# A change to a kernel

A Trainium2 kernel in Tile for eight cores. Each change is traced through the code before it is run; then its result is given, and at the end why.

## The inputs

From the reference program:

~~~python
kernel_name = 'mk_prb_d1_jaxref_r8_77c25b'
~~~

The reference program's inputs, by name, type and shape, before any split over the cores:

~~~text
L0_attn_source: bfloat16 [32, 256, 128]
L0_attn_Wq: bfloat16 [16, 128, 64]
L0_attn_bq: bfloat16 [16, 64]
L0_attn_Wk: bfloat16 [16, 128, 64]
L0_attn_bk: bfloat16 [16, 64]
L0_attn_Wv: bfloat16 [16, 128, 64]
L0_attn_bv: bfloat16 [16, 64]
L0_attn_Wc: bfloat16 [1024, 128]
L0_attn_bc: bfloat16 [128]
L0_ffn_gate_w: bfloat16 [8, 128]
L0_ffn_gate_b: bfloat16 [8]
L0_ffn_w1: bfloat16 [8, 256, 128]
L0_ffn_b1: bfloat16 [8, 256]
L0_ffn_w3: bfloat16 [8, 256, 128]
L0_ffn_b3: bfloat16 [8, 256]
L0_ffn_w2: bfloat16 [8, 128, 128]
L0_ffn_b2: bfloat16 [8, 128]
L0_ffn_sw1: bfloat16 [256, 128]
L0_ffn_sb1: bfloat16 [256]
L0_ffn_sw3: bfloat16 [256, 128]
L0_ffn_sb3: bfloat16 [256]
L0_ffn_sw2: bfloat16 [128, 128]
L0_ffn_sb2: bfloat16 [128]
~~~

## The kernel

This version passes the check below.

~~~python
from concourse import bass, mybir
from concourse.libnrt import PhysicalAddress, fabric_of
F32 = mybir.dt.float32
BF = mybir.dt.bfloat16
I16 = mybir.dt.int16
I32 = mybir.dt.int32
U32 = mybir.dt.uint32
U16 = mybir.dt.uint16
A = mybir.ActivationFunctionType
Op = mybir.AluOpType
AX = mybir.AxisListType
ET = mybir.EngineType
NODE = 128
NB = 23
NH = 192
LAST = 4
NS = 3
def input_shard_spec():
    return {"L0_attn_source": (("core_a", "core_b", "hbm"), None, None)}
def _targets():
    phys_of = {}
    for phys in range(NODE):
        phys_of[PhysicalAddress.from_phys(phys).to_logical()] = phys
    return phys_of
def kernel(tc, ins, outs):
    nc = tc.nc
    PE, DVE, ACT, POOL, SP = nc.tensor, nc.vector, nc.scalar, nc.gpsimd, nc.sync
    g = {k.replace("L0_attn_", "").replace("L0_ffn_", "f_"): v for k, v in ins.items()}
    out = outs[0]
    with (
        tc.sbuf_pool(name="const", bufs=1) as cp,
        tc.sbuf_pool(name="work", bufs=3) as wp,
        tc.psum_pool(name="accp", bufs=1) as ap_,
        tc.psum_pool(name="ps", bufs=6) as pp,
        tc.tile_pool(name="dram", bufs=1, space=bass.MemoryType.DRAM) as dp,
    ):
        def ps(dt=F32):
            return pp.tile([128, 512 if dt == F32 else 1024], dt, name="ps", tag="ps")
        region = tc.manual_schedule(engines={ET.Pool})
        region.__enter__()
        epst = cp.tile([128, 1], F32, name="epst")
        DVE.memset(epst[:], 1e-5)
        scr = cp.tile([128, 1], F32, name="scr")
        sd = cp.tile([128, 8], F32, name="sd")
        ACT.activation(scr[:], epst[:], A.Sqrt)
        warm = cp.tile([128, 512], BF, name="warm")
        DVE.memset(warm[:], 1.0)
        X = cp.tile([128, 4, 2, 128], BF, name="X")
        Xsrc = g["source"][:, :, :].rearrange("b (p i) d -> p b i d", i=2)
        Wr = {w: cp.tile([128, 16, 64], BF, name=w + "r") for w in ("Wk", "Wq", "Wv")}
        Wt = {w: cp.tile([128, 16, 64], BF, name=w + "t") for w in ("Wk", "Wq", "Wv")}
        br = {}
        def wload(w, hh):
            SP.dma_start(out=Wr[w][:, 8 * hh:8 * hh + 8], in_=g[w][8 * hh:8 * hh + 8].rearrange("h d k -> d h k"))
        def bload(w):
            br[w] = cp.tile([1, 16, 64], BF, name="b" + w)
            ACT.dma_start(out=br[w][:], in_=g["b" + w[1]][:, :].unsqueeze(0))
        SP.dma_start(out=X[:, 0:2], in_=Xsrc[:, 0:2])
        ACT.dma_start(out=X[:, 2:4], in_=Xsrc[:, 2:4])
        wload("Wk", 0)
        bload("Wk")
        wload("Wq", 0)
        gwn = cp.tile([8, 128], BF, name="gwn")
        ACT.dma_start(out=gwn[:], in_=g["f_gate_w"][:, :])
        gbB = cp.tile([128, 8], BF, name="gbB")
        ACT.dma_start(out=gbB[:], in_=g["f_gate_b"][:].partition_broadcast(128))
        bload("Wv")
        wload("Wv", 0)
        wload("Wk", 1)
        wload("Wq", 1)
        wload("Wv", 1)
        Wc = cp.tile([128, 8, 128], BF, name="Wcs")
        SP.dma_start(out=Wc[:], in_=g["Wc"][:, :].rearrange("(p q) d -> q p d", q=128))
        wn = {}
        for nm in ("w1", "w3"):
            W = cp.tile([128, 9, 2, 128], BF, name=nm + "n")
            SP.dma_start(out=W[:, 0:8], in_=g["f_" + nm][:, :, :].rearrange("e (f two) d -> f e two d", two=2))
            SP.dma_start(out=W[:, 8], in_=g["f_s" + nm][:, :].rearrange("(f two) d -> f two d", two=2))
            b = cp.tile([128, 9, 2], BF, name=nm + "b")
            bn = nm.replace("w", "b")
            with nc.allow_non_contiguous_dma(reason="small"):
                SP.dma_start(out=b[:, 0:8], in_=g["f_" + bn][:, :].rearrange("e (f two) -> f e two", two=2))
                SP.dma_start(out=b[:, 8], in_=g["f_s" + bn][:].rearrange("(f two) -> f two", two=2))
            wn[nm] = (W, b)
        w2n = cp.tile([128, 9, 128], BF, name="w2n")
        SP.dma_start(out=w2n[:, 0:8], in_=g["f_w2"][:, :, :].rearrange("e d f -> d e f"))
        SP.dma_start(out=w2n[:, 8], in_=g["f_sw2"][:, :])
        brow = cp.tile([10, 128], BF, name="brow")
        SP.dma_start(out=brow[0:8], in_=g["f_b2"][:, :])
        SP.dma_start(out=brow[8:9], in_=g["bc"][:].unsqueeze(0))
        SP.dma_start(out=brow[9:10], in_=g["f_sb2"][:].unsqueeze(0))
        I128 = cp.tile([128, 128], BF, name="I128")
        POOL.memset(I128[:], 1.0)
        POOL.affine_select(out=I128[:], in_=I128[:], pattern=[[1, 128]], base=0, channel_multiplier=-1,
                           compare_op=Op.is_equal, fill=0.0)
        Wd = cp.tile([128, 128], BF, name="Wd")
        POOL.affine_select(out=Wd[:], in_=I128[:], pattern=[[0, 128]], base=127, channel_multiplier=-1, compare_op=Op.is_gt, fill=-1.0)
        POOL.memset(Wd[:, 127:128], 0.0)
        e127 = cp.tile([1, 128], BF, name="e127")
        POOL.memset(e127[:], 0.0)
        POOL.memset(e127[:, 127:128], 1.0)
        M1 = cp.tile([128, 2, 32], BF, name="M1")
        M2 = cp.tile([128, 2, 32], BF, name="M2")
        L1 = cp.tile([128, 2, 64], BF, name="L1")
        L2 = cp.tile([128, 2, 64], BF, name="L2")
        POOL.memset(M2[:], 0.0)
        POOL.memset(L1[:], 0.0)
        POOL.memset(L2[:], 0.0)
        for hh in (0, 64):
            h = slice(hh, hh + 64)
            POOL.affine_select(out=M2[h], in_=M2[h], pattern=[[1, 2], [2, 32]], base=0, channel_multiplier=-1,
                               compare_op=Op.is_ge, fill=-1e30)
            POOL.affine_select(out=L1[h], in_=L1[h], pattern=[[1, 2], [2, 64]], base=0, channel_multiplier=-1,
                               compare_op=Op.not_equal, fill=1.0)
            POOL.affine_select(out=L2[h], in_=L2[h], pattern=[[1, 2], [2, 64]], base=-64, channel_multiplier=-1,
                               compare_op=Op.not_equal, fill=1.0)
        POOL.tensor_copy(M1[:], M2[:])
        for hh in (0, 64):
            POOL.memset(M1[hh:hh + 1], -1e30)
            POOL.memset(L1[hh:hh + 1, :, 0:32], 0.0)
            POOL.memset(L1[hh:hh + 1, :, 32:64], 1.0)
        for _ in range(5):
            PE.matmul(ps()[:], lhsT=warm[:, 0:128], rhs=warm[:], start=True, stop=True)
        ioi = cp.tile([128, NH], I32, name="ioi")
        ioh = cp.tile([128, 128], BF, name="ioh")
        io = cp.tile([128, 24], F32, name="io")
        U = cp.tile([128, 128], BF, name="U")
        tri = cp.tile([128, 8, 8], F32, name="tri")
        H8 = cp.tile([128, 8], F32, name="H8")
        Self = cp.tile([128, 128], F32, name="Self")
        pcol = cp.tile([128, 1], I32, name="pcol")
        pf = cp.tile([128, 1], F32, name="pf")
        def dispatch_consts():
            POOL.iota(ioi[:], pattern=[[1, NH]], base=0, channel_multiplier=0)
            POOL.tensor_copy(io[:], ioi[:, 0:24])
            POOL.tensor_copy(ioh[:], ioi[:, 0:128])
            POOL.memset(U[:], 1.0)
            POOL.affine_select(out=U[:], in_=U[:], pattern=[[1, 128]], base=0, channel_multiplier=-1, compare_op=Op.is_gt, fill=0.0)
            POOL.memset(tri[:], 1.0)
            POOL.affine_select(out=tri[:], in_=tri[:], pattern=[[1, 8], [-1, 8]], base=0, channel_multiplier=0, compare_op=Op.is_gt, fill=0.0)
            POOL.memset(H8[:], 1.0)
            POOL.affine_select(out=H8[:], in_=H8[:], pattern=[[-16, 8]], base=0, channel_multiplier=1, compare_op=Op.is_ge, fill=0.0)
            POOL.affine_select(out=H8[:], in_=H8[:], pattern=[[16, 8]], base=15, channel_multiplier=-1, compare_op=Op.is_ge, fill=0.0)
            POOL.iota(pcol[:], pattern=[[0, 1]], base=0, channel_multiplier=1)
            POOL.tensor_copy(pf[:], pcol[:])
        iot = cp.tile([128, 1024], I16, name="iot")
        zero = cp.tile([128, 256], BF, name="zero")
        def late_consts():
            POOL.memset(Self[:], 0.0)
            for h in range(8):
                POOL.affine_select(out=Self[:], in_=Self[:], pattern=[[0, 8], [-1, 16]], base=-16 * h, channel_multiplier=1, compare_op=Op.not_equal, fill=1.0)
            POOL.iota(iot[:], pattern=[[1, 1024]], base=0, channel_multiplier=0)
        acc = ap_.tile([128, 8, 128], F32, name="acc")
        st = cp.tile([128, 8, 6], F32, name="st")
        mv = cp.tile([128, 8, 2], F32, name="mv")
        rstd = cp.tile([128, 8], F32, name="rstd")
        Xt = X[:].rearrange("p b i d -> p (b i) d")
        xnA = cp.tile([128, 8, 128], BF, name="xnA")
        cw = cp.tile([128, 8, 10], BF, name="cw")
        cwT = cp.tile([10, 8, 128], BF, name="cwT")
        blk = cp.tile([1, 24], I32, name="blk")
        tokidx = cp.tile([128, NH], U16, name="tokidx")
        xs = cp.tile([128, 16 * NH], BF, name="xs")
        tok = cp.tile([128, 24], F32, name="tok")
        VAL = cp.tile([128, 16, 4, 24], BF, name="VAL")
        xT = cp.tile([128, 8, 128], BF, name="xT")
        LO = cp.tile([128, 16, 128], BF, name="LO")
        tab = cp.tile([128, 4, 24], F32, name="tab")
        rowu = cp.tile([128, 24], U32, name="rowu")
        def bc8(ap):
            return ap.to_broadcast([128, 8, 8])
        def biases():
            for t in range(8):
                PE.matmul(acc[:, t], lhsT=cwT[:, t], rhs=brow[:], start=False, stop=False, skip_group_check=True)
        def gate():
            gT = cp.tile([128, 9], BF, name="gT")
            for q in range(2):
                pt = ps(BF)
                for t in range(4):
                    PE.transpose(pt[:, t * 128:(t + 1) * 128], Xt[:, 4 * q + t], I128[:])
                ACT.copy(xT[:, 4 * q:4 * q + 4].rearrange("d t p -> d (t p)"), pt[:, 0:512])
            yield
            pt = ps(BF)
            PE.transpose(pt[:, 0:8], gwn[:], I128[0:8, 0:8])
            DVE.memset(gT[:, 8:9], 1.0)
            DVE.tensor_copy(gT[:, 0:8], pt[:, 0:8])
            pg = ps()
            for t in range(8):
                PE.matmul(pg[:, t * 9:(t + 1) * 9], lhsT=xT[:, t], rhs=gT[:], start=True, stop=True)
            PE.matmul(pg[:, 128:136], lhsT=warm[:, 0:128], rhs=gT[:, 0:8], start=True, stop=True)
            yield
            lg = cp.tile([128, 8, 8], F32, name="lg")
            csum = cp.tile([128, 8], F32, name="csum")
            DVE.tensor_copy(csum[:], pg[:, 128:136])
            mc = cp.tile([128, 8, 8], F32, name="mc")
            DVE.tensor_tensor(mc[:], bc8(mv[:, :, 0:1]), bc8(csum[:].unsqueeze(1)), Op.mult)
            DVE.tensor_tensor(lg[:], pg[:, 0:72].rearrange("p (t e) -> p t e", e=9)[:, :, 0:8], mc[:], Op.subtract)
            DVE.tensor_tensor(lg[:], lg[:], bc8(rstd[:].unsqueeze(2)), Op.mult)
            m8 = cp.tile([128, 8], F32, name="m8")
            DVE.reduce_max(m8[:], lg[:], axis=AX.X)
            DVE.tensor_tensor(lg[:], lg[:], bc8(m8[:].unsqueeze(2)), Op.subtract)
            ex = cp.tile([128, 8, 8], F32, name="ex")
            ACT.activation(ex[:], lg[:], A.Exp)
            yield
            s8 = cp.tile([128, 8], F32, name="s8")
            DVE.reduce_sum(s8[:], ex[:], axis=AX.X)
            DVE.reciprocal(s8[:], s8[:])
            DVE.tensor_tensor(ex[:], ex[:], bc8(s8[:].unsqueeze(2)), Op.mult)
            bia = cp.tile([128, 8, 8], F32, name="bia")
            DVE.tensor_tensor(bia[:], ex[:], bc8(gbB[:].unsqueeze(1)), Op.add)
            top = cp.tile([128, 8, 8], F32, name="top")
            ti = cp.tile([128, 8, 8], U32, name="ti")
            for t in range(8):
                DVE.max(top[:, t], bia[:, t])
            for t in range(8):
                DVE.max_index(ti[:, t], top[:, t], bia[:, t])
            tf = cp.tile([128, 8, 2], F32, name="tf")
            DVE.tensor_copy(tf[:], ti[:, :, 0:2])
            oh = cp.tile([128, 2, 8, 8], F32, name="oh")
            for c in range(2):
                DVE.tensor_tensor(oh[:, c], bc8(tf[:, :, c:c + 1]), bc8(io[:, 0:8].unsqueeze(1)), Op.is_equal)
            mkb = cp.tile([128, 9, 8], BF, name="mkb")
            DVE.memset(mkb[:, 8], 0.0)
            DVE.tensor_tensor(mkb[:, 0:8], oh[:, 0], oh[:, 1], Op.add)
            yield
            pk = ps()
            PE.matmul(pk[:, 0:72], lhsT=U[:], rhs=mkb[:].rearrange("p t e -> p (t e)"), start=True, stop=False)
            for d in range(1, 9):
                PE.matmul(pk[:, 8 * d:72], lhsT=warm[:, 0:128], rhs=mkb[:, 0:9 - d].rearrange("p t e -> p (t e)"), start=False, stop=(d == 8))
            tmp = cp.tile([128, 2, 8, 8], F32, name="tmp")
            cwc = cp.tile([128, 2, 8], F32, name="cwc")
            exB = ex[:].unsqueeze(1).to_broadcast([128, 2, 8, 8])
            DVE.tensor_tensor(tmp[:], oh[:], exB, Op.mult)
            DVE.reduce_sum(cwc[:], tmp[:], axis=AX.X)
            DVE.memset(cw[:], 1.0)
            DVE.tensor_tensor(cw[:, :, 0:8], ex[:], mkb[:, 0:8], Op.mult)
            pkS = cp.tile([128, 72], F32, name="pkS")
            DVE.tensor_copy(pkS[:], pk[:, 0:72])
            nbi = cp.tile([128, 8], I32, name="nbi")
            DVE.tensor_scalar(nbi[:], pkS[:, 64:72], 127.0, None, Op.add)
            DVE.tensor_scalar(nbi[:], nbi[:], 7, None, Op.logical_shift_right)
            nbf = cp.tile([128, 8], F32, name="nbf")
            DVE.tensor_copy(nbf[:], nbi[:])
            t88 = cp.tile([128, 8, 8], F32, name="t88")
            base = cp.tile([128, 8], F32, name="base")
            DVE.tensor_tensor(t88[:], tri[:], bc8(nbf[:].unsqueeze(1)), Op.mult)
            DVE.reduce_sum(base[:], t88[:], axis=AX.X)
            incl = cp.tile([128, 8], F32, name="incl")
            DVE.tensor_tensor(incl, base[:], nbf[:], Op.add)
            bcmp = cp.tile([1, 24, 8], F32, name="bcmp")
            DVE.tensor_tensor(bcmp[:], incl[0:1].unsqueeze(1).to_broadcast([1, 24, 8]), io[0:1].unsqueeze(2).to_broadcast([1, 24, 8]), Op.is_le)
            bef = cp.tile([1, 24], F32, name="bef")
            DVE.reduce_sum(bef[:], bcmp[:], axis=AX.X)
            DVE.tensor_scalar(blk[:], bef[:], 7.0, None, Op.min)
            base128 = cp.tile([128, 8], F32, name="base128")
            DVE.tensor_scalar(base128[:], base[:], 128.0, None, Op.mult)
            pos = cp.tile([128, 8, 8], F32, name="pos")
            DVE.tensor_tensor(pos[:], pkS[:, 0:64].rearrange("p (t e) -> p t e", e=8), bc8(base128[:].unsqueeze(1)), Op.add)
            DVE.tensor_tensor(tmp[:], oh[:], pos[:].unsqueeze(1).to_broadcast([128, 2, 8, 8]), Op.mult)
            slot = cp.tile([128, 2, 8], F32, name="slot")
            DVE.reduce_sum(slot[:], tmp[:], axis=AX.X)
            si = cp.tile([128, 2, 16], I32, name="si")
            sif = si[:].rearrange("p a x -> p (a x)")
            DVE.tensor_copy(sif[:, 0:16], slot[:].rearrange("p c t -> p (c t)"))
            DVE.tensor_scalar(sif[:, 16:32], sif[:, 0:16], 7, None, Op.logical_shift_right)
            DVE.tensor_scalar(sif[:, 0:16], sif[:, 0:16], 127, None, Op.bitwise_and)
            lohi = cp.tile([128, 2, 16], BF, name="lohi")
            DVE.tensor_copy(lohi[:], si[:])
            one = VAL[:, :, 2]
            DVE.tensor_tensor(one, lohi[:, 1].unsqueeze(2).to_broadcast([128, 16, 24]), io[:].unsqueeze(1).to_broadcast([128, 16, 24]), Op.is_equal)
            POOL.tensor_scalar(VAL[:, :, 0], one, pf[:], None, Op.mult)
            POOL.tensor_tensor(VAL[:, :, 1], one, io[:, 0:16].unsqueeze(2).to_broadcast([128, 16, 24]), Op.mult)
            POOL.tensor_tensor(VAL[:, :, 3], one, cwc[:].rearrange("p c t -> p (c t)").unsqueeze(2).to_broadcast([128, 16, 24]), Op.mult)
            for q in range(2):
                DVE.tensor_tensor(LO[:, 8 * q:8 * q + 8], lohi[:, 0, 8 * q:8 * q + 8].unsqueeze(2).to_broadcast([128, 8, 128]),
                                  ioh[:].unsqueeze(1).to_broadcast([128, 8, 128]), Op.is_equal)
            yield
            pi = ps()
            for q in range(16):
                PE.matmul(pi[:, 0:96], lhsT=LO[:, q], rhs=VAL[:, q].rearrange("p v b -> p (v b)"), start=(q == 0), stop=(q == 15))
            DVE.tensor_copy(tab[:].rearrange("p v b -> p (v b)"), pi[:, 0:96])
            v1i = cp.tile([128, 24], I32, name="v1i")
            DVE.tensor_copy(v1i[:], tab[:, 1])
            DVE.tensor_scalar(v1i[:], v1i[:], 7, None, Op.bitwise_and)
            v1f = cp.tile([128, 24], F32, name="v1f")
            DVE.tensor_copy(v1f[:], v1i[:])
            DVE.scalar_tensor_tensor(tok[:], v1f[:], 128.0, tab[:, 0], Op.mult, Op.add)
            R8 = cp.tile([128, 24, 8], F32, name="R8")
            DVE.tensor_tensor(R8[:], tok[:].unsqueeze(2).to_broadcast([128, 24, 8]), H8[:].unsqueeze(1).to_broadcast([128, 24, 8]), Op.mult)
            yield
            pj = ps()
            PE.matmul(pj[:, 0:NH], lhsT=Self[:], rhs=R8[:].rearrange("p x h -> p (x h)"), start=True, stop=True)
            DVE.tensor_copy(tokidx[:], pj[:, 0:NH])
            rowf = cp.tile([128, 24], F32, name="rowf")
            DVE.scalar_tensor_tensor(rowf[:], tab[:, 0], 16.0, tab[:, 1], Op.mult, Op.add)
            inv = cp.tile([128, 24], F32, name="inv")
            DVE.tensor_scalar(inv[:], tab[:, 2], -4096.0, 4096.0, Op.mult, Op.add)
            DVE.tensor_tensor(rowu[:], rowf[:], inv[:], Op.add)
            for q in range(3):
                POOL.indirect_copy(xs[:, 1008 * q:1008 * q + 1020], xnA[:].rearrange("d t p -> d (t p)"), tokidx[:, 63 * q:63 * q + 64],
                                   i_know_this_is_slow=True)
                yield
            pt = ps(BF)
            for t in range(8):
                PE.transpose(pt[0:10, t * 128:(t + 1) * 128], cw[:, t], I128[:])
            DVE.tensor_copy(cwT[:].rearrange("e t p -> e (t p)"), pt[0:10])
            yield
            biases()
        xn = cp.tile([128, 8, 128], BF, name="xn")
        xnJ = cp.tile([128, 4, 2, 2, 64], BF, name="xnJ")
        def norm():
            for t in range(8):
                DVE.bn_stats(st[:, t], Xt[:, t])
            for t in range(8):
                DVE.bn_aggr(mv[:, t], st[:, t])
            ACT.activation(sd[:], mv[:, :, 1], A.Sqrt, bias=epst[:])
            DVE.reciprocal(rstd[:], sd[:])
        def scaled(t0, t1):
            for t in range(t0, t1):
                DVE.tensor_scalar(xn[:, t], Xt[:, t], mv[:, t, 0:1], rstd[:, t:t + 1], Op.subtract, Op.mult)
            DVE.memset(xn[:, t0:t1, 127:128], 1.0)
        def xtrans(hb):
            pt = ps(BF)
            for t in range(4):
                PE.transpose(pt[:, t * 128:(t + 1) * 128], xn[:, 4 * hb + t], I128[:])
            return pt
        def xevac(hb, pt):
            DVE.tensor_copy(xnJ[:, 2 * hb:2 * hb + 2].rearrange("d b j i q -> d b i j q"),
                            pt[:, 0:512].rearrange("d (b i j q) -> d b i j q", b=2, i=2, j=2))
        def wprep(w, hh):
            t = ps()
            PE.matmul(t[:], lhsT=Wd[:], rhs=Wr[w][:, 8 * hh:8 * hh + 8], start=True, stop=(w == "Wq"))
            if w != "Wq":
                PE.matmul(t[:], lhsT=e127[:], rhs=br[w][:, 8 * hh:8 * hh + 8], start=False, stop=True)
            ACT.copy(Wt[w][:, 8 * hh:8 * hh + 8].rearrange("d h k -> d (h k)"), t[:])
        gt = gate()
        def seed():
            for hb in range(2):
                PE.matmul(acc[:, 4 * hb:4 * hb + 4], lhsT=I128[:], rhs=X[:, 2 * hb:2 * hb + 2], start=True, stop=False,
                          skip_group_check=True)
        QTs, KTs, Es, HTs = {}, {}, {}, {}
        AGAIN = -1
        cur = [None]
        def two(p):
            return bass.ds(cur[0] * 2, 2) if p == AGAIN else slice(2 * p, 2 * p + 2)
        xnJf = xnJ[:].rearrange("d b j i q -> d (b j i q)")
        def kproj(p, half=range(2)):
            if 0 in half:
                KTs[p] = wp.tile([128, 4, 2, 2, 64], BF, name="KT", bufs=2)
            for hb in half:
                t = ps()
                PE.matmul(t[:], lhsT=Wt["Wk"][:, two(p)], rhs=xnJf[:, 512 * hb:512 * hb + 512], start=True, stop=True)
                DVE.tensor_copy(KTs[p][:, 2 * hb:2 * hb + 2].rearrange("d b j i q -> d (b j i q)"), t[:])
        def qproj(p, half=range(2)):
            if 0 in half:
                QTs[p] = wp.tile([128, 4, 2, 2, 64], BF, name="QT", bufs=2)
            for hb in half:
                t = ps()
                PE.matmul(t[:], lhsT=Wt["Wq"][:, two(p)], rhs=xnJf[:, 512 * hb:512 * hb + 512], start=True, stop=True)
                ACT.copy(QTs[p][:, 2 * hb:2 * hb + 2].rearrange("d b j i q -> d (b j i q)"), t[:])
        sums = cp.tile([128, 8, 4, 2, 2], F32, name="sums")
        rec = cp.tile([128, 8, 4, 2, 2], F32, name="rec")
        def scores(p, kt, bs, banks):
            nb, w = len(bs), 256 - 128 * kt
            ds_ = [u[:, 0:nb * w].rearrange("k (b w) -> k b w", b=nb) for u in banks]
            lh = [slice(0, 64), slice(64, 128)]
            for k, b in enumerate(bs):
                for d, h in zip(ds_, lh):
                    PE.matmul(d[:, k], lhsT=KTs[p][h, b, kt].rearrange("d i q -> d (i q)"),
                              rhs=QTs[p][h, b, kt:2].rearrange("d j i q -> d (j i q)"), start=(k == 0), stop=False, skip_group_check=True)
            for o, L, M in ((0, L1, M1), (32, L2, M2)):
                for d, h in zip(ds_, lh):
                    PE.matmul(d[:, :, 0:128].rearrange("k b (i q) -> k b i q", i=2)[:, :, :, o:o + 32], lhsT=L[h].rearrange("d i q -> d (i q)"),
                              rhs=M[h].unsqueeze(1).to_broadcast([64, nb, 2, 32]), start=False, stop=True, skip_group_check=True)
        def tree(src, n, w, dst):
            cur = src
            while w > 32:
                w //= 2
                t = wp.tile([128, n, w], F32, name="tr%d" % w)
                POOL.tensor_tensor(t[:], cur[:, :, 0:w], cur[:, :, w:2 * w], Op.add)
                cur = t[:]
            pend.append((dst, cur))
        pend = []
        def scores_0(p):
            E0 = wp.tile([128, 2, 4, 256], BF, name="E0", bufs=2)
            Es[p] = [E0]
            for hb in range(2):
                t = (ps(), ps())
                scores(p, 0, (2 * hb, 2 * hb + 1), t)
                for h in range(2):
                    for k in range(2):
                        ACT.activation(E0[:, h, 2 * hb + k], t[h][:, 256 * k:256 * k + 256], A.Exp, scale=0.125,
                                       accum_out=sums[:, p, 2 * hb + k, 0, h:h + 1])
                if hb == 0:
                    yield
        def scores_1(p):
            E1 = wp.tile([128, 2, 4, 128], BF, name="E1")
            Es[p].append(E1)
            t = (ps(), ps())
            scores(p, 1, range(4), t)
            for h in range(2):
                if p == 7:
                    for b in range(4):
                        ACT.activation(E1[:, h, b], t[h][:, 128 * b:128 * b + 128], A.Exp, scale=0.125, accum_out=sums[:, p, b, 1, h:h + 1])
                    continue
                ACT.activation(E1[:, h].rearrange("k b q -> k (b q)"), t[h][:], A.Exp, scale=0.125)
                tree(E1[:, h], 4, 128, sums[:, p, :, 1, h])
        def recips(p):
            while pend:
                dst, cur = pend.pop(0)
                DVE.reduce_sum(dst, cur, axis=AX.X)
            DVE.reciprocal(rec[:, p], sums[:, p])
        Vs = {}
        def values(p):
            V = wp.tile([128, 4, 2, 2, 64], BF, name="V")
            Vs[p] = V
            for hb in range(2):
                t = ps()
                for b in range(2):
                    for kt in range(2):
                        o = (2 * b + kt) * 128
                        PE.matmul(t[:, o:o + 128], lhsT=xnJ[:, 2 * hb + b, kt].rearrange("d i q -> d (i q)"),
                                  rhs=Wt["Wv"][:, two(p)], start=True, stop=True)
                DVE.tensor_tensor(V[:, 2 * hb:2 * hb + 2].rearrange("k b t h d -> k (b t h) d"), t[:].rearrange("k (x d) -> k x d", d=64),
                                  rec[:, max(p, 0), 2 * hb:2 * hb + 2].rearrange("k b t h -> k (b t h)").unsqueeze(2).to_broadcast([128, 8, 64]), Op.mult)
        def av(p):
            E0, E1 = Es[p]
            HT = wp.tile([128, 4, 2, 128], BF, name="HT", bufs=2)
            HTs[p] = HT
            for hb in range(2):
                t = ps()
                for k in range(2):
                    b = 2 * hb + k
                    d = t[:, 256 * k:256 * k + 256]
                    for h in range(2):
                        PE.matmul(d[64 * h:64 * h + 64], lhsT=Vs[p][:, b, 0, h], rhs=E0[:, h, b], start=True, stop=False)
                    for h in range(2):
                        PE.matmul(d[64 * h:64 * h + 64, 128:256], lhsT=Vs[p][:, b, 1, h], rhs=E1[:, h, b], start=False, stop=True)
                d = HT[:, 2 * hb:2 * hb + 2].rearrange("d b i (j q) -> d b j i q", j=2)
                (ACT.copy if p == 7 and hb else DVE.tensor_copy)(d, t[:].rearrange("d (b j i q) -> d b j i q", b=2, j=2, i=2))
        def project(p):
            for b in range(4):
                for i in range(2):
                    PE.matmul(acc[:, 2 * b + i], lhsT=HTs[p][:, b, i], rhs=Wc[:, bass.ds(cur[0], 1)] if p == AGAIN else Wc[:, p], start=False, stop=False, skip_group_check=True)
        wT = cp.tile([128, 9, 5, 128], BF, name="wT")
        def prep_sub(k, e0, e1):
            W, b = wn[("w1", "w3")[k]]
            Wv_ = W[:, e0:e1].rearrange("f e two d -> f (e two) d")
            n = 2 * (e1 - e0)
            POOL.tensor_tensor(Wv_[:, :, 0:127], Wv_[:, :, 0:127], Wv_[:, :, 127:128].to_broadcast([128, n, 127]), Op.subtract)
            POOL.tensor_copy(Wv_[:, :, 127], b[:, e0:e1].rearrange("f e two -> f (e two)"))
        def prep_tr(e):
            pt = ps(BF)
            for k in range(2):
                PE.transpose(pt[:, k * 128:(k + 1) * 128], wn["w1"][0][:, e, k], I128[:])
                PE.transpose(pt[:, (2 + k) * 128:(3 + k) * 128], wn["w3"][0][:, e, k], I128[:])
            PE.transpose(pt[:, 512:640], w2n[:, e], I128[:])
            ACT.copy(wT[:, e].rearrange("d k f -> d (k f)"), pt[:, 0:640])
        Wb = cp.tile([128, NB, 5, 128], BF, name="Wb")
        def wload_blocks():
            for b in range(NB):
                e = nc.values_load(blk[0:1, b:b + 1], engines=[ET.SP], min_val=0, max_val=7)
                SP.dma_start(out=Wb[:, b].unsqueeze(1), in_=wT[:, bass.ds(e, 1)])
        xnPf = xnA[:].rearrange("d t p -> d (t p)")
        Y = [cp.tile([128, 256], BF, name="Y%d" % c) for c in range(4)]
        R = cp.tile([128, 8, 1024], BF, name="R")
        yd = dp.tile([2048, 128], BF, name="yd")
        OH_ = cp.tile([128, 7, 8, 128], BF, name="OH")
        OH = [OH_[:, k] for k in range(7)]
        scatters = []
        def blocks(u):
            return range(4 * u, min(4 * u + 4, NB)) if u < 6 else range(4)
        Hs = {}
        def tl(nm, n, **k):
            return wp.tile([128, 512], BF, name=nm, **k)[:, 0:n]
        def mm(u, k):
            t = ps()
            if u < 6:
                for i, b in enumerate(blocks(u)):
                    PE.matmul(t[:, 128 * i:128 * i + 128], lhsT=Wb[:, b, k], rhs=xs[:, 128 * b:128 * b + 128], start=True, stop=True)
            else:
                PE.matmul(t[:], lhsT=wT[:, 8, k], rhs=xnPf[:, (u - 6) * 512:(u - 5) * 512], start=True, stop=True)
            return t[:, 0:128 * len(blocks(u))]
        def up_even(u):
            n = 128 * len(blocks(u))
            h = [mm(u, 0), mm(u, 2)]
            c = [tl("h0", n, bufs=2), tl("h2", n, bufs=2)]
            for k in range(2):
                ACT.copy(c[k], h[k])
            u_ = tl("u", n)
            DVE.tensor_tensor(u_, c[0], c[1], Op.mult)
            DVE.tensor_scalar(u_, u_, 7.0, None, Op.min)
            Hs[u] = [n, u_]
        def up_odd(u):
            n = Hs[u][0]
            h1, h3 = mm(u, 1), mm(u, 3)
            c3 = tl("h3", n, bufs=2)
            ACT.copy(c3, h3)
            l = tl("l", n)
            DVE.tensor_tensor(l, h1, c3, Op.mult)
            DVE.tensor_scalar(l, l, -7.0, 1.0, Op.max, Op.add)
            DVE.tensor_scalar(l, l, 8.0, 0.5, Op.min, Op.mult)
            Hs[u].append(l)
        def gated(u):
            n, u_, l = Hs[u]
            th = tl("th", n)
            ACT.activation(th, u_, A.Tanh, scale=0.851)
            if u < 6:
                v, w = tl("v", n), tl("w", n)
            else:
                v, w = (Wr[("Wk", "Wq")[u - 6]][:].rearrange("d h k -> d (h k)")[:, 512 * k:512 * k + 512] for k in range(2))
            DVE.tensor_tensor(v, u_, l, Op.mult)
            DVE.tensor_tensor(w, v, th, Op.mult)
            Hs[u] = [n, v, w]
        def down(u):
            n, v, w = Hs[u]
            if u >= 6:
                for k in range(4):
                    for a in (v, w):
                        PE.matmul(acc[:, 4 * (u - 6) + k], lhsT=a[:, k * 128:(k + 1) * 128], rhs=wT[:, 8, 4], start=False, stop=False, skip_group_check=True)
                return
            t = ps()
            yS = wp.tile([128, 4, 128], BF, name="yS")
            Hs[u] = yS
            m = len(blocks(u))
            for i, b in enumerate(blocks(u)):
                for a in (v, w):
                    PE.matmul(t[:, 128 * i:128 * i + 128], lhsT=a[:, 128 * i:128 * i + 128], rhs=Wb[:, b, 4], start=(a is v), stop=(a is w))
            if u >= NS:
                ACT.copy(yS[:, 0:m].rearrange("s b d -> s (b d)"), t[:, 0:n])
            else:
                DVE.tensor_tensor(yS[:, 0:m], t[:, 0:n].rearrange("s (b d) -> s b d", d=128),
                                  tab[:, 3, 4 * u:4 * u + m].unsqueeze(2).to_broadcast([128, m, 128]), Op.mult)
        def spread(u, c):
            if u >= 6:
                return
            yS = Hs[u]
            if u >= NS:
                for i, b in enumerate(blocks(u)):
                    for k in range(4 * c, 4 * c + 4):
                        PE.matmul(acc[:, k], lhsT=OH[b - 4 * NS][:, k], rhs=yS[:, i], start=False, stop=(b == NB - 1), skip_group_check=True)
                return
            for i in range(2 * c, 2 * c + 2):
                b = 4 * u + i
                x = POOL.indirect_dma_start(out=yd[:, :], out_offset=bass.IndirectOffsetOnAxis(ap=rowu[:, b:b + 1], axis=0), in_=yS[:, i],
                                            in_offset=None, bounds_check=2047, oob_is_err=False)
                for y in scatters:
                    tc.declare_no_dep(x.ins, y.ins, reason="each slot has a row of its own")
                scatters.append(x)
        def experts(order):
            n = len(order)
            for s_ in range(n + 2):
                for f, lag in ((up_even, 0), (gated, 1), (up_odd, 0), (lambda u: spread(u, 0), 2), (down, 1), (lambda u: spread(u, 1), 2)):
                    if 0 <= s_ - lag < n and (order[s_ - lag] < LAST or lag < 2):
                        f(order[s_ - lag])
                        yield
        def v8(x):
            return x.rearrange("s (t p) -> s t p", p=128)
        OH += [LO[:, 8 * k:8 * k + 8] for k in range(2)] + [v8(Wr["Wv"][:].rearrange("d h k -> d (h k)")), xT[:]]
        def onehot(b):
            DVE.tensor_scalar(OH[b - 4 * NS].rearrange("s t p -> s (t p)"), iot[:], tok[:, b:b + 1], tab[:, 3, b:b + 1], Op.is_equal, Op.mult)
        flag = cp.tile([1, 1], I32, name="flag")
        def check_sums():
            sf = sums[:].rearrange("k p b t h -> k (p b t h)")
            cl = VAL[:].rearrange("p q v b -> p (q v b)")[:, 0:256].bitcast(F32)
            DVE.tensor_scalar(cl, sf, 1e-20, 1e30, Op.max, Op.min)
            DVE.tensor_tensor(cl, cl, sf, Op.is_equal)
            ok = cp.tile([128, 1], F32, name="ok")
            DVE.tensor_reduce(ok[:], cl, axis=AX.X, op=Op.min)
            on = cp.tile([128, 1], F32, name="on")
            DVE.memset(on[:], 1.0)
            t = ps()
            PE.matmul(t[0:1, 0:1], lhsT=ok[:], rhs=on[:], start=True, stop=True)
            DVE.tensor_scalar(flag[:], t[0:1, 0:1], 127.5, None, Op.is_lt)
        def safe_exps(kt, bs, E):
            t = (ps(), ps())
            scores(AGAIN, kt, bs, t)
            nb, w = len(bs), 256 - 128 * kt
            for h in range(2):
                m = wp.tile([128, 4], F32, name="m")
                DVE.reduce_max(m[:, 0:nb], t[h][:, 0:nb * w].rearrange("k (b w) -> k b w", b=nb), axis=AX.X)
                DVE.tensor_scalar(m[:, 0:nb], m[:, 0:nb], -0.125, None, Op.mult)
                for k, b in enumerate(bs):
                    ACT.activation(E[:, h, b], t[h][:, w * k:w * k + w], A.Exp, bias=m[:, k:k + 1], scale=0.125,
                                   accum_out=sums[:, 0, b, kt, h:h + 1])
        def attention_again():
            with tc.For_i(0, 8, 1) as i:
                cur[0] = i
                kproj(AGAIN)
                qproj(AGAIN)
                E0 = wp.tile([128, 2, 4, 256], BF, name="E0", bufs=2)
                E1 = wp.tile([128, 2, 4, 128], BF, name="E1")
                Es[AGAIN] = [E0, E1]
                for hb in range(2):
                    safe_exps(0, (2 * hb, 2 * hb + 1), E0)
                safe_exps(1, range(4), E1)
                DVE.reciprocal(rec[:, 0], sums[:, 0])
                values(AGAIN)
                av(AGAIN)
                project(AGAIN)
        early = tc.manual_schedule(engines={ET.DVE, ET.Activation, ET.PE})
        early.__enter__()
        dispatch_consts()
        late_consts()
        POOL.memset(zero[:], 0.0)
        next(gt)
        norm()
        wprep("Wk", 0)
        wprep("Wq", 0)
        ACT.activation(scr[:], sd[:, 7:8], A.Exp)
        scaled(0, 4)
        next(gt)
        pt = xtrans(0)
        scaled(4, 6)
        xevac(0, pt)
        scaled(6, 8)
        kproj(0, (0,))
        qproj(0, (0,))
        pt = xtrans(1)
        xevac(1, pt)
        sc = scores_0(0)
        next(sc)
        kproj(0, (1,))
        qproj(0, (1,))
        next(sc, None)
        next(gt)
        early.__exit__(None, None, None)
        for i in range(2):
            POOL.tensor_copy(xnA[:].rearrange("d (b i) (j q) -> d b i j q", i=2, j=2)[:, :, i], xnJ[:, :, :, i])
        prep_sub(0, 6, 9)
        prep_sub(1, 6, 9)
        kproj(1)
        wprep("Wv", 0)
        scores_1(0)
        prep_sub(0, 3, 6)
        prep_sub(1, 3, 6)
        qproj(1)
        next(gt)
        SP.dma_start(out=yd[:, :].rearrange("(p x c) d -> p x (c d)", x=8, c=2), in_=zero[:].unsqueeze(1).to_broadcast([128, 8, 256]))
        shared = experts((6, 7))
        routed = experts(range(6))
        count = [0]
        def ffn(n):
            for _ in range(n):
                if next(shared, shared) is shared:
                    next(routed, None)
                    count[0] += 1
        for p in range(8):
            if p == 0:
                prep_sub(0, 0, 3)
                prep_sub(1, 0, 3)
            recips(p)
            if p < 7:
                for _ in scores_0(p + 1):
                    pass
            values(p)
            if p > 0:
                project(p - 1)
            if p == 0:
                for w in ("Wk", "Wq", "Wv"):
                    wprep(w, 1)
                seed()
            if p == 2:
                next(gt)
            n = ((0, 0, 0), (2, 2, 2), (1, 1, 0), (0, 2, 2), (2, 2, 2), (2, 2, 2), (3, 2, 3), (3, 3, 3))[p]
            ffn(n[0])
            if p < 6:
                kproj(p + 2)
            if p < 7:
                scores_1(p + 1)
            ffn(n[1])
            av(p)
            if p == 7:
                check_sums()
            if p == 0:
                next(gt)
            if p < 6:
                qproj(p + 2)
            if p < 3:
                for e in range(6 - 3 * p, 9 - 3 * p):
                    prep_tr(e)
            if p in (2, 3, 4):
                next(gt)
            if p == 2:
                wload_blocks()
            if p in (5, 6):
                next(gt, None)
            ffn(n[2])
            if p in (4, 5, 6):
                for b in range(4 * NS, NB)[p - 4::3]:
                    onehot(b)
        project(7)
        ffn(max(0, 20 - count[0]))
        Yt = cp.tile([128, 2, 8, 128], BF, name="Yt")
        SP.dma_start(out=Yt[:].rearrange("p c t d -> p (c t) d"), in_=yd[:, :].rearrange("(p x) d -> p x d", x=16))
        for _ in routed:
            pass
        unsafe = nc.values_load(flag[0:1, 0:1], min_val=0, max_val=1)
        with tc.If(unsafe != 0):
            seed()
            attention_again()
            with tc.For_i(0, 8, 1) as i:
                t = bass.ds(i, 1)
                PE.matmul(acc[:, t], lhsT=cwT[:, t], rhs=brow[:], start=False, stop=False, skip_group_check=True)
                for u in range(NS, LAST):
                    for k, b in enumerate(blocks(u)):
                        PE.matmul(acc[:, t], lhsT=OH[b - 4 * NS][:, t], rhs=Hs[u][:, k], start=False, stop=False, skip_group_check=True)
            with tc.For_i(0, 4, 1) as i:
                for u in (6, 7):
                    for a in Hs[u][1:]:
                        PE.matmul(acc[:, bass.ds(i + 4 * (u - 6), 1)], lhsT=a[:, bass.ds(i * 128, 128)], rhs=wT[:, 8, 4], start=False, stop=False, skip_group_check=True)
        got = []
        for c in (0, 2, 1, 3):
            for u in range(LAST, 6):
                for k, b in enumerate(blocks(u)):
                    for t in (2 * c, 2 * c + 1):
                        PE.matmul(acc[:, t], lhsT=OH[b - 4 * NS][:, t], rhs=Hs[u][:, k], start=False, stop=False, skip_group_check=True)
            for k in range(2):
                PE.matmul(acc[:, 2 * c:2 * c + 2], lhsT=I128[:], rhs=Yt[:, k, 2 * c:2 * c + 2], start=False, stop=(k == 1), skip_group_check=True)
            y = (DVE.tensor_copy if c < 2 else ACT.copy)(Y[c][:], acc[:, 2 * c:2 * c + 2].rearrange("p t d -> p (t d)"))
            for z in got:
                tc.declare_no_dep(y.ins, z.ins, reason="both only read")
            got.append(y)
        region.__exit__(None, None, None)
        phys_of = _targets()
        fab = fabric_of(nc.trn_type)
        ENG = [ET.Pool, ET.SP]
        with tc.collective(replica_groups=[list(range(8))], shared_outs=[R[:]], sems=4) as cc:
            for arm in tc.SwitchCoreId(ENG, n=128):
                rank = arm.logical % 8
                to = PhysicalAddress.from_phys(phys_of[arm.logical - rank], node_id=arm.node_id_4)
                m = fab.reachable_engines(arm.pa.rid, int(arm.pa.se_id), to.rid, int(to.se_id))
                n_eng = bin(m).count("1")
                if rank == 0:
                    cc.wait_entry_barrier(synchronizes=[R[:]])
                    for c in (0, 2, 1, 3):
                        cc.wait_inc(cc.sems[c], 3 * 16 + 4 * 8, acquire=[R[:, :, 256 * c:256 * c + 256]])
                        SP.dma_start(out=out[4 + c::4].rearrange("r (p i) d -> p r (i d)", i=2),
                                     in_=R[:, 1:8, 256 * c:256 * c + 256])
                        SP.dma_start(out=out[c].rearrange("(p i) d -> p (i d)", i=2), in_=Y[c][:])
                else:
                    assert n_eng == (16 if rank < 4 else 8)
                    for c in (0, 2, 1, 3):
                        cc.remote_dma(R[:, rank, 256 * c:256 * c + 256], Y[c][:], remote_sem=cc.sems[c],
                                      pid=to.pnc, routing_id=to.rid, dma_engine_mask=m)
~~~

## The check

Each version is built for the chip and then run in the instruction-level simulator with its race detector on. The run must end, and the outputs must be finite and agree with the reference within bounds. A version can fail by a data race, a semaphore race, a deadlock, NaN or inf, wrong values, a read of memory that it has not written, or a refusal by the build. The simulator fills memory that was never written with NaN and refuses most reads of bytes that still belong to an earlier tile. Tile gives a tile its slot at its first write; tiles of one tag take their slots in the order in which the code first writes them, while other ready work may be reordered; a deadlock over slots is found when the kernel is built.

## Change 1, to the kernel above

~~~diff
--- before.py
+++ after.py
@@ -711,12 +711,12 @@
                         PE.matmul(acc[:, bass.ds(i + 4 * (u - 6), 1)], lhsT=a[:, bass.ds(i * 128, 128)], rhs=wT[:, 8, 4], start=False, stop=False, skip_group_check=True)
         got = []
         for c in (0, 2, 1, 3):
-            for u in range(LAST, 6):
-                for k, b in enumerate(blocks(u)):
-                    for t in (2 * c, 2 * c + 1):
-                        PE.matmul(acc[:, t], lhsT=OH[b - 4 * NS][:, t], rhs=Hs[u][:, k], start=False, stop=False, skip_group_check=True)
-            for k in range(2):
-                PE.matmul(acc[:, 2 * c:2 * c + 2], lhsT=I128[:], rhs=Yt[:, k, 2 * c:2 * c + 2], start=False, stop=(k == 1), skip_group_check=True)
+            mms = [(OH[b - 4 * NS][:, t], Hs[u][:, k], acc[:, t]) for u in range(LAST, 6) for k, b in enumerate(blocks(u)) for t in (2 * c, 2 * c + 1)]
+            mms += [(I128[:], Yt[:, k, 2 * c:2 * c + 2], acc[:, 2 * c:2 * c + 2]) for k in range(2)]
+            for l, r, o in mms:
+                x = PE.matmul(o, lhsT=l, rhs=r, start=False, stop=(o is mms[-1][2]), skip_group_check=True)
+                for z in got:
+                    tc.declare_no_dep(x.ins, z.ins, reason="columns of other batches")
             y = (DVE.tensor_copy if c < 2 else ACT.copy)(Y[c][:], acc[:, 2 * c:2 * c + 2].rearrange("p t d -> p (t d)"))
             for z in got:
                 tc.declare_no_dep(y.ins, z.ins, reason="both only read")
~~~

### Trace

1. Hunk, one line per part.
 - The two nested matmul loops become a list `mms` of (lhsT, rhs, out): 14 one-hot products and two `I128` by `Yt` products per `c`. All outputs lie in `acc`.
 - `stop=` becomes `o is mms[-1][2]`.
 - Each matmul `x` gets `tc.declare_no_dep(x.ins, z.ins, ...)` against every earlier evacuation in `got`. No pool tag, shape or semaphore is named.

2. List contents. `LAST` is 4, so u is 4 and 5: `blocks(4)` is 16..19 and `blocks(5)` is 20..22, since `NB` is 23. Seven blocks times two t give 14 entries, in the old order u, k, t. `OH[b - 12]` runs 4..10; `OH` has 7 + 2 + 1 + 1 = 11 entries, so the last index is in range. The `Yt` pair follows with k = 0, 1, as before. Operands are the same SBUF tiles, bf16, with writers unchanged.

3. Is `stop` altered? Each entry builds its own access object, so identity holds only for the last tuple. That is the k = 1 product, which previously had `stop=(k == 1)`. `start` stays False throughout, so no has_written bit is cleared. This closes with the same flags.

4. Do new names shadow something needed later? `l, r, o, x, mms` are locals of `kernel`; the later code uses `R`, `m`, `Y`, `out`. Nested functions that use `l` or `x` bind their own. Nothing breaks.

5. Banks. `acc = ap_.tile([128, 8, 128], F32, ...)` is 4096 bytes per partition, two banks of 2048. t 0..3 is the first bank, t 4..7 the second. So c = 0 and c = 1 share the first bank; c = 2 and c = 3 share the second. The evacuations are `DVE.tensor_copy if c < 2 else ACT.copy`: the first bank is read by the vector engine, the second by the scalar engine.

6. First trip, c = 0: `got` is empty, so nothing is declared. Sixteen matmuls write t 0, 1. Evacuation y0 reads t 0, 1 after them; that true dependency is untouched, because y0 is not yet in `got` when the matmuls are made.

7. Second trip, c = 2: `got` = [y0]. The matmuls write t 4, 5 in the second bank while y0 reads the first. Different banks, so the dropped edge costs nothing here. y2 on ACT waits for these matmuls.

8. Third trip, c = 1: `got` = [y0, y2]. The matmuls write t 2, 3, bytes 1024..2047 of the first bank. y0 reads bytes 0..1023 of that same bank, on all four quadrants. The stated reason "columns of other batches" is true of bytes. Does byte disjointness suffice? The Trainium skill's PSUM page says that a TensorE write and a VectorE read of one bank and quadrant collide even on disjoint columns, that the hardware does not arbitrate, and that the reader can get wrong data. So the dropped edge was the one guarding the bank.

9. Does another edge order y0 before the c = 1 matmuls? Their operands `OH`, `Hs`, `Yt` and `I128` come from earlier instructions, none from y0. y0 writes `Y[0]`, read only in the collective part. y2 has its own no-dep with y0, and the c = 1 matmuls have no-dep with y2 too. PE queue order only places c = 1 after the c = 2 matmuls, which do not wait on y0. No path exists.

10. Does duration separate them? The c = 2 trip has 14 products of 128 columns and two of 256, roughly 14 x 56 + 2 x 109, about 1.0 us warm. y0 covers 256 fp32 elements from PSUM, about (120 + 256) / 0.96, near 0.4 us. So y0 would often finish first in time. That is pacing, not order: the engines are independent, and nothing makes PE wait if DVE starts y0 late. A detector that follows ordering would report the pair; one that needs overlap in time might not. The printed lines do not show which it is.

11. Last trip, c = 3: matmuls write t 6, 7 in the second bank, while y2 (ACT) reads t 4, 5 in it. The edge to y2 is dropped as well, with only the c = 1 matmuls between. The same fault occurs a second time. The later dependency y3 after its matmuls remains.

12. Weighing. Values, flags, indices and space are unchanged. The fault is PE against DVE in the first bank at c = 1, then PE against ACT in the second bank at c = 3, both unordered. The forecast is a data race of the bank-conflict kind, met first at c = 1. The doubt left is that the intervening batch gives time separation and the bytes are disjoint.

Verdict before the run: it fails with a data race (chance of passing: 27 in 100).

### Result

The version failed with a data race.

~~~text
concourse.bass_interp.WorkerRaceCondition: Worker process crashed during simulation: 1 (exit code 1), 2 (exit code 1), 3 (exit code 1), 4 (exit code 1), 5 (exit code 1), 6 (exit code 1), 7 (exit code 1), 8 (exit code 1)
Worker 1 raised bass_rust.PsumBankConflict: PSUM bank conflict (core 0): PE WRITE(acc_225) and the earlier DVE READ(acc_225) both use PSUM bank 0, partitions 0-31, and nothing orders them: the earlier instruction is DVE instruction #246 and engine PE is only synchronized with DVE instructions through #245. Two engines may not access one 2048-byte PSUM bank within the same 32-partition quadrant at the same time, reads included and whether or not their bytes overlap (here partitions 0-127 on DVE and 0-127 on PE): the bank is one single-ported RAM per partition and the hardware does not arbitrate [cut]
Prior Instruction I-2428 : DVE TensorCopy wait:S[PE_88]>=928 out=[dt.bfloat16@Y0_247_set:[[256, 128], [1, 256]]] in=[dt.float32@acc_225_set:[[1024, 128], [1, 256]]]  update:S[DVE_88]++1 layer=timed_kernel
Current Instruction I-2446 :  PE Matmult out=[dt.float32@acc_225_set+256:[[1024, 128], [1, 128]]] in=[dt.bfloat16@yS_2142_set:[[512, 128], [1, 128]], dt.bfloat16@OH_253_set+4352:[[7168, 128], [1, 128]]] start_tensor_calc=False stop_tensor_calc=False tile_size=(128, 128) tile_position=(0, 0) ldweights=False  layer=timed_kernel
Prior Instruction Traceback:
File "kernel.py", line 720, in kernel
y = (DVE.tensor_copy if c < 2 else ACT.copy)(Y[c][:], acc[:, 2 * c:2 * c + 2].rearrange("p t d -> p (t d)"))
~~~

## Why change 1 failed

Another version passed the same check. Against the failing version:

~~~diff
--- before.py
+++ after.py
@@ -669,9 +669,9 @@
             if p < 7:
                 scores_1(p + 1)
             ffn(n[1])
-            av(p)
             if p == 7:
                 check_sums()
+            av(p)
             if p == 0:
                 next(gt)
             if p < 6:
@@ -715,12 +715,13 @@
             mms += [(I128[:], Yt[:, k, 2 * c:2 * c + 2], acc[:, 2 * c:2 * c + 2]) for k in range(2)]
             for l, r, o in mms:
                 x = PE.matmul(o, lhsT=l, rhs=r, start=False, stop=(o is mms[-1][2]), skip_group_check=True)
-                for z in got:
-                    tc.declare_no_dep(x.ins, z.ins, reason="columns of other batches")
+                for cz, z in got:
+                    if (cz < 2) != (c < 2):
+                        tc.declare_no_dep(x.ins, z.ins, reason="another bank")
             y = (DVE.tensor_copy if c < 2 else ACT.copy)(Y[c][:], acc[:, 2 * c:2 * c + 2].rearrange("p t d -> p (t d)"))
-            for z in got:
+            for _, z in got:
                 tc.declare_no_dep(y.ins, z.ins, reason="both only read")
-            got.append(y)
+            got.append((c, y))
         region.__exit__(None, None, None)
         phys_of = _targets()
         fab = fabric_of(nc.trn_type)
~~~

`acc` is [128, 8, 128] in F32, 4096 bytes per partition, so two 2048-byte banks: t 0..3 and t 4..7. In the order `(0, 2, 1, 3)`, the batches c = 0 and c = 1 share the first bank.

`for z in got: tc.declare_no_dep(x.ins, z.ins, reason="columns of other batches")` drops the edge from every earlier evacuation to each new matmul. At c = 1 the matmul I-2446 writes `acc_225` from element 256 on (t = 2), while I-2428, the `DVE.tensor_copy` into `Y0`, reads elements 0..255 of the same bank. I-2428 is DVE instruction #246, and PE is synchronized only through #245, so nothing orders the pair.

The deciding rule stands in the message and in the Trainium skill's PSUM page: two engines may not access one bank in the same quadrant at once, disjoint columns included.

The repair stores `(c, y)` in `got` and drops the edge only under `if (cz < 2) != (c < 2)`, that is, for the other bank. The same-bank edges return, which cures the fault. The move of `av(p)` has no part in it.

On a chip nothing makes PE wait for the copy; if the two overlap, the PSUM page gives `PSUM_COLLISION` and mostly wrong read data. How often they overlap is not run.

The trace in hindsight. Steps 8 and 9 decided it: same bank, disjoint bytes, no other path from the first copy to the c = 1 matmuls. The message names exactly that pair.

Recounted: 7 blocks times 2 columns is 14 products plus 2; `OH` has 7 + 2 + 1 + 1 = 11 entries; 14 x 56 + 2 x 109 is 1002 ns; (120 + 256) / 0.96 is 392 ns. 

Step 10 left open whether a detector needs overlap in time; the result settles it, since the text says "nothing orders them". Step 11's second pair, matmuls of c = 3 against the `ACT.copy` of c = 2, was not reached by the run. It follows from the same lines, and the passing version lacks it: (2 < 2) equals (3 < 2), so that edge stays.

To carry over. When a `declare_no_dep` between a matmul and a PSUM evacuation is justified by disjoint columns, work out the 2048-byte bank of each side from the tile's shape. The edge may go only if bank or quadrant differs, or another path orders the two.
